# A change to a kernel

A Trainium2 kernel in raw Bass. Each change is traced through the code before it is run; then its result is given, and at the end why.

## The inputs

From the reference program:

~~~python
kernel_name = 'mk_adj_preln_d2_adj_r2_5f3689'
~~~

The reference program's inputs, by name, type and shape:

~~~text
x: float32 [4096, 128]
adj: float32 [4096, 4096]
L0_gnn_weight: float32 [128, 128]
L0_gnn_bias: float32 [128]
L1_gnn_context: float32 [4096, 256]
L1_gnn_W_common: float32 [128, 256]
L1_gnn_w_left: float32 [128]
L1_gnn_b_left: float32 []
L1_gnn_w_right: float32 [128]
L1_gnn_b_right: float32 []
~~~

## The kernel

This version passes the check below. Parts that the changes do not touch are left out, as marked.

~~~python
import math
from contextlib import ExitStack
import concourse.bass as bass
from concourse import mybir
F32 = mybir.dt.float32
F16 = mybir.dt.float16
BF16 = mybir.dt.bfloat16
I8 = mybir.dt.int8
ALU = mybir.AluOpType
ACT = mybir.ActivationFunctionType
AX_X = mybir.AxisListType.X
RMAX = bass.bass_isa.ReduceOp.max
P = 128
Q = 32
NQ = P // Q
L = 4
CH = L * P
XSLOTS = 4
HB = 2
HALVES = L // HB
TSLOTS = 4
XT_AHEAD = 4
BESIDE = 8
STORE_AT, LOAD_AT = 4, 7
LOW, HIGH = range(NQ // 2), range(NQ // 2, NQ)
MIN_NORM2 = 1e-30
MAX_NORM = 1.0 - 1e-5
ARTANH_RIM = 6.103033822758835
ARTANH_CLIP = 1.0 - 1e-7
LN_EPS = 1e-5
SLOPE = 0.2
SCALE = 4096.0
class Steps:
    def __init__(self, eng, sem, base=0):
        self.eng, self.sem, self.base, self.n = eng, sem, base, 0
    def __call__(self, ins):
        self.n += 1
        ins.then_inc(self.sem, 1)
        self.eng.wait_ge(self.sem, self.base + self.n)
def bass_two_graph_layers(nc, x, adj, weight, bias, context, w_common, w_left, b_left, w_right, b_right, out):
    N, D = x.shape
    C = context.shape[1]
    NK = N // P
    NC = N // CH
    TH = NC * HALVES
    GW = 2 * D + 2
    assert D == P and NC % 2 == 0 and NC >= 4 and w_common.shape == (P, C)
    with ExitStack() as ctx:
        def sb(name, shape, dt):
            return ctx.enter_context(nc.sbuf_tensor(name, shape, dt))
        def sem(name):
            return ctx.enter_context(nc.semaphore(name))
        mask = sb("mask", [P, NC, NK, CH], I8)
        h2_room = sb("h2_room", [P, NK * D * 4], I8)
        XT_BYTES = NK * D * 4
        phase_1_bytes = XT_BYTES + XSLOTS * CH * L * 4 + TSLOTS * CH * 4
        phase_2_bytes = 2 * NK * GW * 2 + 3 * 2 * L * CH * 2
        room = sb("room", [P, max(phase_1_bytes, phase_2_bytes) + CH * 4], I8)
        relu_u = sb("relu_u", [P, L, D], F32)
        xk = sb("xk", [P, L, D], F32)
        ident = sb("ident", [P, P], F32)
        r_col = sb("r_col", [P, NK], F32)
        factors = sb("factors", [P, 4, NK], F32)
        a_col, b_col, s1_col, s0_col = (factors[:, n, :] for n in range(4))
        post = sb("post", [P, 64], F32)
        stats = sb("stats", [P, L, 6], F32)
        mv = sb("mv", [P, L, 2], F32)
        powers = sb("powers", [P, 2 * L], F32)
        constants = sb("constants", [P, 3], F32)
        def view(tensor, offset, shape, dt):
            size = {F32: 4, F16: 2, BF16: 2}[dt]
            n = 1
            for s in shape:
                n *= s
            v = tensor[:, offset:offset + n * size].bitcast(dt)
            if len(shape) == 2:
                v = v.rearrange("p (a b) -> p a b", a=shape[0])
            if len(shape) == 3:
                v = v.rearrange("p (a b c) -> p a b c", a=shape[0], b=shape[1])
            return v
        o = 0
        xt = view(room, o, [NK, D], F32)
        o += NK * D * 4
        loaded = view(room, o, [XSLOTS, L * NQ, L * Q], F32)
        o += XSLOTS * CH * L * 4
        turned = view(room, o, [TSLOTS, CH], F32)
        o = room.shape[1] - CH * 4
        support_T = view(room, o, [CH], F32)
        half_slot = L * CH * 2
        nl_at = XT_BYTES
        assert nl_at == 4 * half_slot and (NC - XSLOTS) % XSLOTS == 0
        nl_even = view(room, nl_at, [CH], F32)
        o = nl_at + CH * 4
        G = [None, None]
# ... lines 95 to 113 left out
        def tmp(shape):
            n = 4
            for d in shape:
                n *= d
            place[0] -= n
            assert place[0] >= NK * CH
            return view(scratch, place[0], shape, F32)
# ... lines 121 to 128 left out
        def products_in(t):
            return t.rearrange("p k d -> p (k d)")[:, 0:BESIDE * C].rearrange("p (k c) -> p k c", c=C)
# ... lines 131 to 133 left out
        def late(shape):
            nonlocal spare_at
            at = spare_at
            spare_at += math.prod(shape) * 4
            assert spare_at <= NK * D * 4
            return view(h2_room, at, shape, F32)
# ... lines 140 to 142 left out
        ps = ctx.enter_context(nc.psum_tensor("ps", [P, 8, 512], F32))
# ... lines 144 to 148 left out
        nl_dram = nc.dram_tensor("neg_left", (NK, P), F32, kind="Internal").ap()
        top_dram = nc.dram_tensor("top_right", (P, 1), F32, kind="Internal").ap()
        weights_in, context_weights_in = sem("weights_in"), sem("context_weights_in")
        x_in_sem, cx_in = [sem(f"x_loaded_{l}") for l in range(L)], [sem(f"context_loaded_{l}") for l in range(L)]
        zeroed, ident_made, powers_made = sem("ident_zeroed"), sem("ident_made"), sem("powers_made")
        adj_in = [sem(f"adj_loaded_{s}") for s in range(XSLOTS)]
        block_turned, block_multiplied, half_signed = sem("block_turned"), sem("block_multiplied"), sem("half_signed")
        dve_step, pool_step, weight_heads, weights_summed = (sem("dve_step"), sem("pool_step"), sem("weight_heads"),
                                                            sem("weights_summed"))
# ... lines 158 to 161 left out
                                                          sem("h_ready"))
        hT_turned, hT_copied, h_squared = sem("hT_turned"), sem("hT_copied"), sem("h_squared")
        mx_done, mx_squared, mx_copied = sem("mx_done"), sem("mx_squared"), sem("mx_copied")
        roots_asked, roots_done = sem("roots_asked"), sem("roots_done")
        act_asked, act_done = sem("act_asked"), sem("act_done")
        tangent_scales, fb_ready, xt_ready = sem("tangent_scales"), sem("fb_ready"), sem("xt_ready")
        v_made, v_copied = sem("v_made"), sem("v_copied")
        beside_step, nl_stored, factors_ready = sem("beside_step"), sem("nl_stored"), sem("factors_ready")
        r_ready, top_ready = sem("r_ready"), sem("top_ready")
        neg_ready, neg_turned = sem("neg_ready"), sem("neg_turned")
        top_stored, top_loaded = sem("top_stored"), sem("top_loaded")
        exponents_ready, exponentials_done = sem("exponents_ready"), sem("exponentials_done")
        post_step = sem("post_step")
        support_copied, support_turned = sem("support_copied"), sem("support_turned")
        relu_ready, u_squared, relu_squared = sem("relu_ready"), sem("u_squared"), sem("relu_squared")
        sums_ready, norms_ready = sem("sums_ready"), sem("norms_ready")
        shrunk_ready, tanh_ready = sem("shrunk_ready"), sem("tanh_ready")
        xk_loaded, x1_ready, x1_stored = sem("xk_loaded"), sem("x1_ready"), sem("x1_stored")
        var_ready, norm2_ready, h2_ready = sem("var_ready"), sem("norm2_ready"), sem("h2_ready")
        nl_loaded = [sem("nl_loaded_even"), sem("nl_loaded_odd")]
        weight_cols = sem("weight_cols")
        head_ready, rest_ready, rest0_ready = sem("head_ready"), sem("rest_ready"), sem("rest0_ready")
        edges_ready, signs_ready, compared, coded = (sem("edges_ready"), sem("signs_ready"), sem("compared"),
                                                     sem("coded"))
        parts_ready, parts_used = sem("parts_ready"), sem("parts_used")
        rows_summed, neg_scaled, rows_taken = sem("rows_summed"), sem("neg_scaled"), sem("rows_taken")
        recip_ready, summed_read, final_step = sem("recip_ready"), sem("summed_read"), sem("final_step")
        y_relu, rest0_scaled, head0_ready = sem("y_relu"), sem("rest0_scaled"), sem("head0_ready")
        x1_loaded, y_ready, out_stored = sem("x1_loaded"), sem("y_ready"), sem("out_stored")
        def nodes(t):
            return t.rearrange("(s b l q) d -> s b q l d", b=NQ, l=L, q=Q)
        x_n, out_n = nodes(x), nodes(out)
        x_l, cx_l = (t.rearrange("(s b l q) d -> l b q s d", b=NQ, l=L, q=Q) for t in (x, context))
        adj_n = adj.rearrange("(s r p) (g b j) -> s g b p r j", r=CH // Q, p=Q, b=NQ, j=L * Q)
        def pick(view_, c):
            if isinstance(c, int):
                return view_[c]
            v = view_[bass.ds(c, 1)]
            names = "abdefg"[:len(v.shape) - 1]
            return v.rearrange(f"z {' '.join(names)} -> (z {names[0]}) {' '.join(names[1:])}")
        def chunked(eng, chunk):
            chunk(0, 0)
            chunk(1, 1)
            with eng.Fori(1, NC // 2) as pair:
                chunk(pair * 2, 0)
                chunk(pair * 2 + 1, 1)
        def cols(t, start, n):
            return t[:, start:start + n] if isinstance(start, int) else t[:, bass.ds(start, n)]
        def nl_count(c, parity):
            if isinstance(c, int):
                return 16 * (c // 2 + 1)
            return c * 8 + (8 if parity else 16)
        def slot(c, g):
            return g % 3 if isinstance(c, int) and c == 0 else (3, 4, 0, 1)[g % 4]
        def compared_by_dve(c, g):
            return L if isinstance(c, int) and c == 0 and g == 0 else HB
        def by_l(t, l, j=None):
            v = t.rearrange("p (s l) d -> p l s d", l=L)[:, l]
            return v if j is None else v[:, j * L:(j + 1) * L]
        def cols_l(t, l, j=None):
            v = t.rearrange("p (s l) -> p l s", l=L)[:, l]
            return v if j is None else v[:, j * L:(j + 1) * L]
        groups = [(u // 2, u % 2, [L * s + u // 2 for s in range(L * (u % 2), L * (u % 2) + L)])
                  for u in range(NK // L)]
        NG = len(groups)
        assert NK // L // 2 == L
        def store_x1(eng, p, blocks):
            eng.wait_ge(x1_ready, p + 1)
            for b in blocks:
                eng.dma_start(out_n[p, b], xk[b * Q:(b + 1) * Q]).then_inc(x1_stored, 16)
        def load_x(eng, p, blocks):
            if p:
                eng.wait_ge(x1_stored, p * (16 * NQ))
                eng.wait_ge(h2_ready, p)
            for b in blocks:
                eng.dma_start(xk[b * Q:(b + 1) * Q], x_n[p, b]).then_inc(xk_loaded, 16)
        block = ctx.enter_context(nc.Block())
        @block.sync
        def _(sp):
            def load_nodes(t, src, into, blocks):
                for l in range(L):
                    for b in blocks:
                        sp.dma_start(by_l(t, l)[b * Q:(b + 1) * Q], src[l, b]).then_inc(into[l], 16)
            load_nodes(x_in, x_l, x_in_sem, LOW)
            for l in range(L):
                sp.wait_ge(x_in_sem[l], 16 * NQ)
            def load(c):
                for g in range(NC):
                    first_tiles = c == 0 and g < XSLOTS
                    if not first_tiles:
                        sp.wait_ge(half_signed, c * TH + HALVES * (g - XSLOTS + 1))
                    for b in (0, 2, 1, 3) if first_tiles else LOW:
                        sp.dma_start(loaded[b * Q:(b + 1) * Q, g % XSLOTS], adj_n[c, g, b]).then_inc(
                            adj_in[g % XSLOTS], 16)
                    if c == 0 and g == XSLOTS - 1:
                        load_nodes(cx, cx_l, cx_in, range(NQ))
                    if g == STORE_AT and c >= 2:
                        store_x1(sp, c - 2, LOW)
                    if g == LOAD_AT and c >= 1:
                        load_x(sp, c - 1, LOW)
            def neg_left_row(c, parity):
                sp.dma_start(nl[parity], (nl_dram[c * L:(c + 1) * L] if isinstance(c, int) else
                                          nl_dram[bass.ds(c * L, L)]).rearrange("(a l) p -> a (l p)", a=1)
                             .broadcast_to([P, CH])).then_inc(nl_loaded[parity], 16)
            for c in range(NC):
                load(c)
            sp.wait_ge(nl_stored, 16 * NQ)
            sp.wait_ge(block_turned, NC * NK - (XSLOTS - 1) * L)
            neg_left_row(0, 0)
            store_x1(sp, NC - 2, range(NQ))
            load_x(sp, NC - 1, range(NQ))
            def rows_out(p):
                os = pick(out_n, p)
                for b in range(NQ):
                    sp.dma_start(x1k[b * Q:(b + 1) * Q], os[b]).then_inc(x1_loaded, 16)
                sp.wait_ge(y_ready, p + 1)
                for b in range(NQ):
                    sp.dma_start(os[b], y[b * Q:(b + 1) * Q]).then_inc(out_stored, 16)
            def chunk_of_phase_2(c, parity):
                sp.wait_ge(parts_ready, c * NC - NC)
                neg_left_row(c, parity)
                rows_out(c - 2)
            store_x1(sp, NC - 1, range(NQ))
            neg_left_row(1, 1)
            sp.wait_ge(x1_stored, NC * 16 * NQ)
            sp.wait_ge(rest_ready, NK)
            sp.wait_ge(rest0_ready, NC)
            with sp.Fori(1, NC // 2) as pair:
                chunk_of_phase_2(pair * 2, 0)
                chunk_of_phase_2(pair * 2 + 1, 1)
            rows_out(NC - 2)
            for b in range(NQ):
                sp.dma_start(x1k[b * Q:(b + 1) * Q], out_n[NC - 1, b]).then_inc(x1_loaded, 16)
            for l in range(0, L, 2):
                sp.wait_ge(y_ready, NC + l // 2)
                for b in range(NQ):
                    sp.dma_start(out_n[NC - 1, b][:, l:l + 2], y[b * Q:(b + 1) * Q, l:l + 2]).then_inc(out_stored, 16)
            sp.wait_ge(out_stored, (NC + 1) * 16 * NQ)
        @block.gpsimd
        def _(pool):
            for n, value in enumerate((SLOPE, SCALE, 0.0)):
                nc.gpsimd.memset(constants[:, n:n + 1], value)
            nc.gpsimd.memset(powers[:, 0:L], -0.5)
            nc.gpsimd.memset(powers[:, L:2 * L], 0.5).then_inc(powers_made, 1)
            nc.gpsimd.memset(ident[:], 0.0).then_inc(zeroed, 1)
            pool.wait_ge(zeroed, 1)
            nc.gpsimd.affine_select(out=ident[:], in_=ident[:], compare_op=ALU.not_equal, fill=1.0, base=0,
                                    pattern=[[-1, P]], channel_multiplier=1).then_inc(ident_made, 1)
            pool.dma_start(Wc, w_common).then_inc(context_weights_in, 16)
            for n, w in enumerate((w_left, w_right)):
                pool.dma_start(wlr[:, n:n + 1], w.rearrange("(d a) -> d a", a=1)).then_inc(context_weights_in, 16)
            for n, w in enumerate((b_left, b_right)):
                pool.dma_start(wlr[:, 2 + n:3 + n], w.broadcast_to([P, 1])).then_inc(context_weights_in, 16)
            pool.wait_ge(powers_made, 1)
            inv_root, root = (powers[:, n:n + 1] for n in (0, L))
            def power(dst, src, exponent):
                n = src.shape[1]
                return nc.gpsimd.tensor_tensor(dst, src, exponent.broadcast_to([P, n]), ALU.pow)
            def square_h(u):
                l, j, ks = groups[u]
                pool.wait_ge(h_ready, L * (u + 1))
                nc.gpsimd.tensor_tensor(by_l(x_in, l, j), by_l(h, l, j), by_l(h, l, j), ALU.mult).then_inc(h_squared, 1)
            for l in range(L):
                pool.wait_ge(var0_ready, l + 1)
                power(cols_l(sv[:, 2, :], l), cols_l(sv[:, 0, :], l), inv_root).then_inc(rstd0_ready, 1)
                if l == 0:
                    pool.wait_ge(bias_summed, 1)
                    power(post[:, 1:2], post[:, 0:1], root)
                    power(post[:, 3:4], post[:, 0:1], inv_root).then_inc(bias_powers, 1)
                if 0 < l < L - 1:
                    square_h(l - 1)
            for u in range(NG + 1):
                if L - 2 <= u < NG:
                    square_h(u)
                if u >= 2 and u % 2 == 0:
                    l, j, ks = groups[u - 2]
                    pool.wait_ge(mx_copied, u - 1)
                    pool.wait_ge(h_squared, u - 1)
                    got = by_l(mx, l, j)[:, :, 0:D]
                    nc.gpsimd.tensor_tensor(by_l(h, l, j), got, got, ALU.mult).then_inc(mx_squared, 1)
            pool.wait_ge(context_weights_in, 16 * 5)
            nc.gpsimd.tensor_copy(w_wide, wlr[:, 0:2].unsqueeze(2).broadcast_to([P, 2, P])).then_inc(w_widened, 1)
            side, tt = Steps(pool, beside_step), nc.gpsimd.tensor_tensor
            def product_of(w, part):
                ks = slice(part * BESIDE, (part + 1) * BESIDE)
                room_of = first_products if part == last_part else products
                side(tt(room_of, cx[:, ks, :], v_rows[:, w, :].unsqueeze(1).broadcast_to([P, BESIDE, C]), ALU.mult))
            def sum_of(w, part):
                ks = slice(part * BESIDE, (part + 1) * BESIDE)
                room_of = first_products if part == last_part else products
                n = C // 2
                while n:
                    dst = room_of[:, :, 0:n] if n > 1 else lr[:, w, ks].unsqueeze(2)
                    side(tt(dst, room_of[:, :, 0:n], room_of[:, :, n:2 * n], ALU.add))
                    n //= 2
            def sums_and_rows():
                tt(r_col[:], lr[:, 1, :], wlr[:, 3:4].broadcast_to([P, NK]), ALU.add).then_inc(r_ready, 1)
                side(tt(lr[:, 0, :], lr[:, 0, :], wlr[:, 2:3].broadcast_to([P, NK]), ALU.add))
                tt(neg_l, constants[:, 2:3].broadcast_to([P, NK]), lr[:, 0, :], ALU.subtract).then_inc(neg_ready, 1)
            def store_largest():
                pool.wait_ge(neg_turned, 1)
                for b in range(NQ):
                    pool.dma_start(nl_dram[:, b * Q:(b + 1) * Q], neg_rows[b * Q:(b + 1) * Q]).then_inc(nl_stored, 16)
                pool.wait_ge(top_ready, 1)
                pool.dma_start(top_dram, extreme[:, 0:1]).then_inc(top_stored, 16)
            def everyones_largest():
                pool.wait_ge(top_stored, 16)
                pool.dma_start(top_row, top_dram.rearrange("p a -> a p").broadcast_to([P, P])).then_inc(top_loaded, 16)
            def exponents():
                pool.wait_ge(top_ready, 2)
                R = extreme[:, 1:2].broadcast_to([P, NK])
                side(tt(a_col, lr[:, 0, :], R, ALU.add))
                side(tt(s1_col, r_col[:], R, ALU.subtract))
                side(tt(b_col, a_col, constants[:, 0:1].broadcast_to([P, NK]), ALU.mult))
                side(tt(s0_col, s1_col, constants[:, 0:1].broadcast_to([P, NK]), ALU.mult))
                nc.gpsimd.tensor_scalar(lr[:, 0, :], a_col, 0.0, None, ALU.max)
                side(nc.gpsimd.tensor_scalar(neg_l, a_col, 0.0, SLOPE, ALU.min, ALU.mult))
                side(tt(lr[:, 0, :], lr[:, 0, :], neg_l, ALU.add))
                tt(a_col, a_col, lr[:, 0, :], ALU.subtract).then_inc(exponents_ready, 1)
                tt(b_col, b_col, lr[:, 0, :], ALU.subtract).then_inc(exponents_ready, 1)
            def scaled_weights():
                pool.wait_ge(exponentials_done, 1)
                two = factors[:, 2:4, :].rearrange("p a k -> p (a k)")
                tt(two, two, constants[:, 1:2].broadcast_to([P, 2 * NK]), ALU.mult).then_inc(factors_ready, 1)
            part_order = [last_part] + list(range(last_part))
            turns = [(w, part) for part in part_order for w in range(2)]
            def beside(n):
                w, part = turns[n // 2] if n < 2 * len(turns) else (None, None)
                if part is not None:
                    product_of(w, part) if n % 2 == 0 else sum_of(w, part)
                elif n == 2 * len(turns):
                    sums_and_rows()
                elif n == 2 * len(turns) + 1:
                    store_largest()
                elif n == 2 * len(turns) + 2:
                    everyones_largest()
                elif n == 2 * len(turns) + 3:
                    exponents()
            def shrink(p):
                UI, RN, F, VN = (post[:, a:a + L] for a in (8, 12, 20, 24))
                pool.wait_ge(sums_ready, p + 1)
                chain = Steps(pool, post_step, p * POOL_POST)
                chain(tt(post[:, 8:16], post[:, 0:8], powers[:], ALU.pow))
                chain(nc.gpsimd.tensor_scalar(F, UI, ARTANH_RIM, 1.0, ALU.mult, ALU.min))
                tt(VN, F, RN, ALU.mult).then_inc(shrunk_ready, 1)
                chain(tt(post[:, 16:20], post[:, 4:8], powers[:, 0:L], ALU.pow))
            def residual(p):
                INV, TH_, TF, CO = (post[:, a:a + L] for a in (16, 28, 32, 56))
                pool.wait_ge(tanh_ready, p + 1)
                chain = Steps(pool, post_step, p * POOL_POST + 3)
                chain(nc.gpsimd.tensor_scalar(TF, TH_, MAX_NORM, None, ALU.min))
                chain(tt(CO, TF, INV, ALU.mult))
                chain(tt(relu_u[:], relu_u[:], CO.unsqueeze(2).broadcast_to([P, L, D]), ALU.mult))
                pool.wait_ge(xk_loaded, p * (16 * NQ) + 16 * NQ)
                tt(xk[:], relu_u[:], xk[:], ALU.add).then_inc(x1_ready, 1)
            def affine(p):
                pool.wait_ge(var_ready, p + 1)
                chain = Steps(pool, post_step, p * POOL_POST + 6)
                nc.gpsimd.tensor_scalar(post[:, 44:48], mv[:, :, 0], -1.0, None, ALU.mult)
                chain(tt(post[:, 48:52], post[:, 40:44], powers[:, 0:L], ALU.pow))
                tt(post[:, 36:40], post[:, 44:48], post[:, 48:52], ALU.mult).then_inc(norm2_ready, 1)
            POOL_POST = 7
            pool.wait_ge(v_copied, 1)
            for l in range(L):
                pool.wait_ge(cx_in[l], 16 * NQ)
            pool.wait_ge(xt_ready, NK)
            beside(0)
            beside(1)
            for p in range(NC - 1):
                shrink(p)
                beside(3 * p + 2)
                if p == NC - 2:
                    scaled_weights()
                residual(p)
                beside(3 * p + 3)
                affine(p)
                beside(3 * p + 4)
            pool.wait_ge(weight_cols, 1)
            for g in range(NC):
                ks, place_of = (slice(n * L, n * L + L) for n in (g, (g - 1) % NC))
                scaled, head, rest = h2[:, place_of, :], G[0][:, ks, 0:D], G[0][:, ks, D:2 * D]
                pool.wait_ge(h2_ready, g + 1)
                if g:
                    pool.wait_ge(rest_ready, g * L)
                weight_0 = s0_col[:, ks].unsqueeze(2).broadcast_to([P, L, D])
                nc.gpsimd.tensor_tensor(scaled, h2[:, ks, :], weight_0, ALU.mult).then_inc(rest0_scaled, 1)
                nc.gpsimd.tensor_tensor(head, h2[:, ks, :], weight_0, ALU.mult).then_inc(head0_ready, 1)
                pool.wait_ge(rest0_scaled, g + 1)
                pool.wait_ge(head0_ready, g + 1)
                nc.gpsimd.tensor_tensor(rest, scaled, head, ALU.subtract).then_inc(rest0_ready, 1)
                if g == 1:
                    shrink(NC - 1)
                if g == 2:
                    residual(NC - 1)
                if g == 4:
                    affine(NC - 1)
            def last_steps(c, parity):
                step = Steps(pool, pool_step, c)
                pool.wait_ge(recip_ready, c + 1)
                if not (isinstance(c, int) and c == 0):
                    pool.wait_ge(out_stored, c * (16 * NQ))
                step(nc.gpsimd.tensor_tensor(y, summed[:, :, 0:D], summed[:, :, D:2 * D], ALU.add))
                ins = nc.gpsimd.tensor_tensor(y, y, post[:, 52:52 + L].unsqueeze(2).broadcast_to([P, L, D]), ALU.mult)
                ins.then_inc(summed_read, 1)
                pool.wait_ge(y_relu, c + 1)
                pool.wait_ge(x1_loaded, c * (16 * NQ) + 16 * NQ)
                nc.gpsimd.tensor_tensor(y, y, x1k, ALU.add).then_inc(y_ready, 1)
            last_steps(0, 0)
            last_steps(1, 1)
            with pool.Fori(1, NC // 2 - 1) as pair:
                last_steps(pair * 2, 0)
                last_steps(pair * 2 + 1, 1)
            last_steps(NC - 2, 0)
        @block.tensor
        def _(pe):
            pe.wait_ge(ident_made, 1)
            pe.wait_ge(weights_in, 16 * 3)
            pe.transpose(ps_W[:, 0:P], W_in, ident[:]).then_inc(small_turned, 1)
            pe.wait_ge(bias_ready, 1)
            pe.matmul(ps_W[:, P:P + 1], W_in, hb_colv, start=True, stop=True).then_inc(small_turned, 1)
            for u in range(NG + 1):
                if u < NG:
                    pe.wait_ge(h_ready, L * (u + 1))
                    if u >= 2:
                        pe.wait_ge(hT_copied, u - 1)
                    for n, k in enumerate(groups[u][2]):
                        mm = pe.transpose(ps_hT[u % 2][:, n * P:(n + 1) * P], h[:, k, :], ident[:])
                    mm.then_inc(hT_turned, 1)
                if u >= 1:
                    t = u - 1
                    pe.wait_ge(hT_copied, t + 1)
                    if t == 0:
                        pe.wait_ge(wt_copied, 1)
                    if t >= 2:
                        pe.wait_ge(mx_copied, t - 1)
                    for n, k in enumerate(groups[t][2]):
                        lhs = hT[:, t % 2, n * P:(n + 1) * P]
                        mm = pe.matmul(ps_mx[t % 2][:, n // 2, n % 2, :], lhs, WT, start=True, stop=True)
                    mm.then_inc(mx_done, 1)
            pe.wait_ge(w_widened, 1)
            for w in range(2):
                mm = pe.matmul(ps_v[:, w * C:(w + 1) * C], w_wide[:, w, :], Wc, start=True, stop=True)
            mm.then_inc(v_made, 1)
            def turn_support(p):
                pe.wait_ge(support_copied, p + 1)
                if not (isinstance(p, int) and p == 0):
                    pe.wait_ge(relu_ready, p)
                    pe.wait_ge(u_squared, p)
                for l in range(L):
                    mm = pe.transpose(support[:, l, :], support_T[:, l * P:(l + 1) * P], ident[:])
                mm.then_inc(support_turned, 1)
            def product(c, parity):
                number = isinstance(c, int)
                if not number or c >= 2:
                    pe.wait_ge(support_copied, c - 1)
                for k in range(NK):
                    pe.wait_ge(block_turned, c * NK + k + 1)
                    if number and c == 0:
                        pe.wait_ge(xt_ready, k + 1)
                    pe.matmul(acc[parity], xt[:, k, :], turned[:, k % TSLOTS, :],
                              start=(k == 0), stop=(k == NK - 1)).then_inc(block_multiplied, 1)
                    if k == 2 and not (number and c == 0):
                        turn_support(c - 1)
# ... lines 525 to 552 left out
        def _(act):
            def load_x_high(l):
                for b in HIGH:
                    act.dma_start(by_l(x_in, l)[b * Q:(b + 1) * Q], x_l[l, b]).then_inc(x_in_sem[l], 16)
            load_x_high(0)
# ... lines 558 to 560 left out
            def load_high(rows, g):
                for b in HIGH:
                    act.dma_start(loaded[b * Q:(b + 1) * Q, g % XSLOTS], rows[g, b]).then_inc(adj_in[g % XSLOTS], 16)
            for l in range(1, L):
                load_x_high(l)
            def copy_hT(u):
                act.wait_ge(hT_turned, u + 1)
                if u >= 2:
                    act.wait_ge(mx_done, u - 1)
                nc.scalar.activation(hT[:, u % 2, :], ps_hT[u % 2], ACT.Copy).then_inc(hT_copied, 1)
            def copy_mx(u):
                l, j, ks = groups[u]
                act.wait_ge(mx_done, u + 1)
                nc.scalar.activation(by_l(mx, l, j).rearrange("p (n a) d -> p n a d", a=2), ps_mx[u % 2],
                                     ACT.Copy).then_inc(mx_copied, 1)
# ... lines 576 to 600 left out
                nc.scalar.activation(sv[:, row:row + rows, :], sv[:, row:row + rows, :], fn).then_inc(done, 1)
                if n == 0:
                    act.wait_ge(v_made, 1)
                    nc.scalar.activation(v_rows.rearrange("p a b -> p (a b)"), ps_v, ACT.Copy).then_inc(v_copied, 1)
            def bias_part(k):
                if k >= XT_AHEAD:
                    act.wait_ge(xt_ready, k - XT_AHEAD + 1)
                nc.scalar.activation(fb[:, k % XT_AHEAD, :], hb, ACT.Copy, scale=sv[:, 14, k:k + 1]).then_inc(
                    fb_ready, 1)
            act.wait_ge(tangent_scales, 1)
            for k in range(XT_AHEAD):
                bias_part(k)
            def post_steps(p):
                row = p * L
                def copy():
                    act.wait_ge(block_multiplied, p * NK + NK)
                    if not (isinstance(p, int) and p == 0):
                        act.wait_ge(support_turned, p)
                    nc.scalar.activation(support_T[:], acc_of[0], ACT.Copy).then_inc(support_copied, 1)
                def squares():
                    act.wait_ge(relu_ready, p + 1)
                    nc.scalar.activation(sq1, support, ACT.Square).then_inc(u_squared, 1)
                    nc.scalar.activation(sq2, relu_u[:], ACT.Square).then_inc(relu_squared, 1)
                def tanh():
                    act.wait_ge(shrunk_ready, p + 1)
                    nc.scalar.activation(post[:, 28:32], post[:, 24:28], ACT.Tanh).then_inc(tanh_ready, 1)
                def normed():
                    act.wait_ge(norm2_ready, p + 1)
                    if isinstance(p, int) and p == NC - 1:
                        act.wait_ge(rest0_ready, 1)
                    for l in range(L):
                        dst = (h2[:, row + l, :] if isinstance(p, int) else
                               h2[:, bass.ds(row + l, 1), :].rearrange("p o d -> p (o d)"))
                        ins = nc.scalar.activation(dst, xk[:, l, :], ACT.Relu, bias=post[:, 36 + l:37 + l],
                                                   scale=post[:, 48 + l:49 + l])
                    ins.then_inc(h2_ready, 1)
                return copy, squares, tanh, normed
            acc_of = [None]
            def signs(c, parity):
                number = isinstance(c, int)
                acc_of[0] = acc[1 - parity]
                steps = {}
                if c >= 1:
                    copy, squares, tanh, _ = post_steps(c - 1)
                    steps = {0: copy, 4: squares, 9: tanh}
                if c >= 2:
                    steps[2] = post_steps(c - 2)[3]
                if c == NC - 1:
                    steps[7] = exponentials
                mc = mask[:, c] if number else mask[:, bass.ds(c, 1)].rearrange("p o k i -> p (o k) i")
                for half in range(TH):
                    act.wait_ge(block_turned, c * NK + HB * (half + 1))
                    slots = half % HALVES * HB
                    nc.scalar.activation(mc[:, half * HB:(half + 1) * HB, :], turned[:, slots:slots + HB, :],
                                         ACT.Sign).then_inc(half_signed, 1)
                    if number and c == 0:
                        for k in range(XT_AHEAD + half * HB, min(NK, XT_AHEAD + (half + 1) * HB)):
                            bias_part(k)
                    if half in steps:
                        steps[half]()
                    if half % HALVES == HALVES - 1:
                        tile = half // HALVES + XSLOTS
                        if tile < NC:
                            load_high(adj_n[c], tile)
                        elif c < NC - 1:
                            load_high(adj_n[c + 1], tile - NC)
                        if tile == STORE_AT and c >= 2:
                            store_x1(act, c - 2, HIGH)
                        if tile == LOAD_AT and c >= 1:
                            load_x(act, c - 1, HIGH)
            def exponentials():
                act.wait_ge(exponents_ready, 2)
                every = factors[:].rearrange("p a k -> p (a k)")
                nc.scalar.activation(every, every, ACT.Exp).then_inc(exponentials_done, 1)
            for c in range(NC):
                signs(c, c % 2)
            acc_of[0] = acc[1]
            last_copy, last_squares, last_tanh, last_normed = post_steps(NC - 1)
            last_copy()
            post_steps(NC - 2)[3]()
            act.wait_ge(half_signed, NC * TH)
            def heads(g):
                act.wait_ge(h2_ready, g + 1)
                for k in range(g * L, g * L + L):
                    nc.scalar.activation(G[1][:, k, 0:D], h2[:, k, :], ACT.Copy,
                                         scale=s1_col[:, k:k + 1]).then_inc(head_ready, 1)
            def edges(c, parity):
                number = isinstance(c, int)
                mc = mask[:, c] if number else mask[:, bass.ds(c, 1)].rearrange("p o k i -> p (o k) i")
                for g in range(NC):
                    if number and c == 0 and g:
                        heads(g)
                    if number and c == 0:
                        if g >= 3:
                            act.wait_ge(parts_used, g - 2)
                    elif number and c == 1 and g < 2:
                        act.wait_ge(edges_ready, NC)
                    elif g == 3:
                        act.wait_ge(rows_summed, c * L)
                    else:
                        act.wait_ge(parts_used, c * (NC - 1) + g - 3 if g > 3 else
                                    c * (NC - 1) - (NC - 1) + g + 5)
                    nc.scalar.activation(neg[slot(c, g)], mc[:, g * L:(g + 1) * L, :], ACT.Relu,
                                         scale=4.0).then_inc(edges_ready, 1)
                    if g == (1 if number else 2) and not (number and c == 0):
                        scale_rows(c - 1)
                    if g == 0:
                        act.wait_ge(nl_loaded[parity], nl_count(c, parity))
                    ins = None
                    for kk in range(compared_by_dve(c, g), L):
                        k = g * L + kk
                        ins = nc.scalar.activation(pos[slot(c, g)][:, kk, :], nl[parity], ACT.Sign, scale=-1.0,
                                                   bias=r_col[:, k:k + 1])
                    if ins is not None:
                        ins.then_inc(signs_ready, 1)
                    if number and c == 0 and g == 0:
                        heads(g)
                        last_squares()
                    if number and c == 0 and g == 2:
                        last_tanh()
                    if number and c == 0 and g == 6:
                        last_normed()
                    if g == NC // 2 and not (number and c == 0):
                        relu_rows(c - 1)
            def relu_rows(p):
                act.wait_ge(summed_read, p + 1)
                nc.scalar.activation(y, y, ACT.Relu).then_inc(y_relu, 1)
            def scale_rows(p):
                for t in range(L):
                    act.wait_ge(rows_summed, p * L + t + 1)
                    if not (isinstance(p, int) and p == 0 and t < 2):
                        act.wait_ge(rows_taken, p * L + t - 1)
                    nc.scalar.activation(neg_part[:, t % 2, :], ps[:, 2 * t, 0:GW], ACT.Copy,
                                         scale=cols(b_col, p * L + t, 1)).then_inc(neg_scaled, 1)
            chunked(act, edges)
            scale_rows(NC - 1)
        @block.vector
        def _(dve):
            v = nc.vector
            step = Steps(dve, dve_step)
            def affine0(l):
                dve.wait_ge(rstd0_ready, l + 1)
                v.scalar_tensor_tensor(out=cols_l(sv[:, 3, :], l), in0=by_l(mv0, l)[:, :, 0], scalar=-1.0,
                                       in1=cols_l(sv[:, 2, :], l), op0=ALU.mult, op1=ALU.mult).then_inc(
                    affine_ready, 1)
            for l in range(L):
                dve.wait_ge(x_in_sem[l], 16 * NQ)
                ks = range(l, NK, L)
                for k in ks:
# ... lines 750 to 773 left out
            def turn_block(c, k):
                g, l = k // L, k % L
                if l == 0:
                    dve.wait_ge(adj_in[g % XSLOTS], c * (16 * NQ * NC // XSLOTS) + 16 * NQ * (g // XSLOTS + 1))
                if not (isinstance(c, int) and c == 0 and k < TSLOTS):
                    dve.wait_ge(block_multiplied, c * NK + k - TSLOTS + 1)
                    if k % HB == 0:
                        dve.wait_ge(half_signed, c * TH + (k - TSLOTS) // HB + 1)
                v.transpose(
                    turned[:, k % TSLOTS, :].rearrange("p (l b i) -> p b l i", l=L, b=NQ),
                    loaded[:, g % XSLOTS, :, l * Q:(l + 1) * Q].rearrange("p (b l) q -> p b l q", b=NQ)).then_inc(
                    block_turned, 1)
            for u in range(NG + 2):
                if u < NG:
# ... lines 788 to 804 left out
            MB = mx[:, :, D]
# ... lines 806 to 832 left out
            XY = sv[:, 16, :]
            step(v.tensor_tensor(XY, P1, MB, ALU.mult))
            step(v.tensor_scalar(XY, XY, 2.0, 1.0, ALU.mult, ALU.add))
            A, B, DEN = sv[:, 17, :], sv[:, 18, :], sv[:, 19, :]
# ... lines 837 to 858 left out
            def tangent(k):
                dve.wait_ge(fb_ready, k + 1)
                v.scalar_tensor_tensor(out=xt[:, k, :], in0=mx[:, k, 0:D], scalar=T1[:, k:k + 1],
                                       in1=fb[:, k % XT_AHEAD, :], op0=ALU.mult, op1=ALU.add).then_inc(xt_ready, 1)
            POST = 3
            def post_steps(p):
                first = isinstance(p, int) and p == 0
                chain = Steps(dve, dve_step, p * POST + step.n)
                def relu():
                    dve.wait_ge(support_turned, p + 1)
                    if not first:
                        dve.wait_ge(x1_ready, p)
                    v.tensor_scalar(relu_u[:], support, 0.0, None, ALU.max).then_inc(relu_ready, 1)
                def sums_u():
                    dve.wait_ge(u_squared, p + 1)
                    v.reduce_sum(post[:, 0:4], sq1, AX_X)
                def sums_relu():
                    dve.wait_ge(relu_squared, p + 1)
                    chain(v.reduce_sum(post[:, 4:8], sq2, AX_X))
                    v.tensor_scalar(post[:, 0:8], post[:, 0:8], MIN_NORM2, None, ALU.max).then_inc(sums_ready, 1)
                def spread(ls):
                    if ls[0] == 0:
                        dve.wait_ge(x1_ready, p + 1)
                    for l in ls:
                        ins = v.bn_stats(stats[:, l, :], xk[:, l, :])
                    if ls[-1] == L - 1:
                        chain(ins)
                def variance():
                    v.memset(post[:, 61:62], 0.0)
                    for l in range(L):
                        ins = v.bn_aggr(mv[:, l, :], stats[:, l, :])
                    chain(ins)
                    v.tensor_scalar(post[:, 40:44], mv[:, :, 1], LN_EPS, None, ALU.add).then_inc(var_ready, 1)
# ... lines 892 to 914 left out
            def compare(c, parity, g):
                if isinstance(c, int) and c == 0 and g == 0:
                    dve.wait_ge(block_multiplied, (NC - 1) * NK + NK // 2)
                    dve.wait_ge(nl_loaded[0], 16)
                else:
                    dve.wait_ge(edges_ready, c * NC + g + 1)
                for kk in range(compared_by_dve(c, g)):
                    k = g * L + kk
                    ins = v.tensor_scalar(pos[slot(c, g)][:, kk, :], nl[parity], r_col[:, k:k + 1], -1.0,
                                          ALU.is_le, ALU.add)
                ins.then_inc(compared, 1)
            compare(0, 0, 0)
            dve.wait_ge(block_multiplied, NC * NK)
            dve.wait_ge(half_signed, NC * TH)
            dve.wait_ge(factors_ready, 1)
            for w, s_col in ((0, s0_col), (1, s1_col)):
# ... lines 931 to 937 left out
            def rests(g, part):
                first = g * L + part * HB if g else 0
                for k in range(first, g * L + (part + 1) * HB) if g or part else ():
                    dve.wait_ge(head_ready, k + 1)
                    v.scalar_tensor_tensor(out=G[1][:, k, D:2 * D], in0=h2[:, k, :], scalar=s1_col[:, k:k + 1],
                                           in1=G[1][:, k, 0:D], op0=ALU.mult, op1=ALU.subtract).then_inc(
                        rest_ready, 1)
# ... lines 945 to 977 left out
            def take(p, t):
                if t == 0 and not (isinstance(p, int) and p == 0):
                    dve.wait_ge(summed_read, p)
                dve.wait_ge(neg_scaled, p * L + t + 1)
                v.scalar_tensor_tensor(out=summed[:, t, :], in0=ps[:, 2 * t + 1, 0:GW],
                                       scalar=cols(a_col, p * L + t, 1), in1=neg_part[:, t % 2, :],
                                       op0=ALU.mult, op1=ALU.add).then_inc(rows_taken, 1)
            def take_rows(p):
                for t in range(L):
                    take(p, t)
                dve.wait_ge(rows_taken, p * L + L)
                v.tensor_tensor(post[:, 56:60], summed[:, :, 2 * D], summed[:, :, 2 * D + 1], ALU.add).then_inc(
                    weights_summed, 1)
                dve.wait_ge(weights_summed, p + 1)
                v.reciprocal(post[:, 52:56], post[:, 56:60]).then_inc(recip_ready, 1)
            chunked(dve, split)
            final = Steps(dve, final_step)
            for l in range(0, L, 2):
                take(NC - 1, l)
                take(NC - 1, l + 1)
                if l == 0:
                    dve.wait_ge(out_stored, (NC - 1) * (16 * NQ))
                two = slice(l, l + 2)
                dve.wait_ge(rows_taken, (NC - 1) * L + l + 2)
# ... lines 1002 to 1006 left out
                final(ins)
                dve.wait_ge(x1_loaded, NC * (16 * NQ))
                v.tensor_tensor(y[:, two], y[:, two], x1k[:, two], ALU.add).then_inc(y_ready, 1)
_INS = ['x', 'adj', 'L0_gnn_weight', 'L0_gnn_bias', 'L1_gnn_context', 'L1_gnn_W_common', 'L1_gnn_w_left',
        'L1_gnn_b_left', 'L1_gnn_w_right', 'L1_gnn_b_right']
_OUTS = [((4096, 128), 'float32')]
def kernel(**inputs):
# ... lines 1014 to 1019 left out
    for name in _INS:
# ... lines 1021 to 1024 left out
        args.append(nc.dram_tensor(f"in_{name}_dram", a.shape, _mybir.dt.from_np(a.dtype), kind="ExternalInput").ap())
    for i, (shape, dtype) in enumerate(_OUTS):
        dt = _mybir.dt.from_np(_np.dtype(dtype))
        args.append(nc.dram_tensor(f"out_{i}_dram", shape, dt, kind="ExternalOutput").ap())
# ... lines 1029 to 1032 left out
~~~

## The check

Each version is built for the chip and then run in the instruction-level simulator with its race detector on. The run must end, and the outputs must be finite and agree with the reference within bounds. A version can fail by a data race, a semaphore race, a deadlock, NaN or inf, wrong values, a read of memory that it has not written, or a refusal by the build. The simulator fills memory that was never written with NaN and refuses most reads of bytes that still belong to an earlier tile. The race detector takes semaphore waits and drains, with what follows from them, as order. Queue order serves between TensorE's matmuls and transposes, except in the row-tile case below; on another engine it does not order a compute instruction's write after an earlier compute instruction's read, whatever the distance. It also counts as data races, when nothing orders them, two engines on one PSUM bank and 32-partition quadrant, reads included; two matmuls from different row tiles of one tiling mode into one bank and quadrant; and two Pool instructions in which different Q7 cores both read or both write the same 16 partitions, the cores being counted from each operand's start partition. A wait on an engine's compute instruction covers its earlier compute instructions. Most reads of SBUF or PSUM bytes last written under another tensor's name are refused, padding included.

## Change 1, to the kernel above

~~~diff
--- before.py
+++ after.py
@@ -21,7 +21,6 @@
 TSLOTS = 4
 XT_AHEAD = 4
 BESIDE = 8
-STORE_AT, LOAD_AT = 4, 7
 LOW, HIGH = range(NQ // 2), range(NQ // 2, NQ)
 MIN_NORM2 = 1e-30
 MAX_NORM = 1.0 - 1e-5
@@ -225,16 +224,6 @@
                   for u in range(NK // L)]
         NG = len(groups)
         assert NK // L // 2 == L
-        def store_x1(eng, p, blocks):
-            eng.wait_ge(x1_ready, p + 1)
-            for b in blocks:
-                eng.dma_start(out_n[p, b], xk[b * Q:(b + 1) * Q]).then_inc(x1_stored, 16)
-        def load_x(eng, p, blocks):
-            if p:
-                eng.wait_ge(x1_stored, p * (16 * NQ))
-                eng.wait_ge(h2_ready, p)
-            for b in blocks:
-                eng.dma_start(xk[b * Q:(b + 1) * Q], x_n[p, b]).then_inc(xk_loaded, 16)
         block = ctx.enter_context(nc.Block())
         @block.sync
         def _(sp):
@@ -249,16 +238,12 @@
                 for g in range(NC):
                     first_tiles = c == 0 and g < XSLOTS
                     if not first_tiles:
-                        sp.wait_ge(half_signed, c * TH + HALVES * (g - XSLOTS + 1))
+                        sp.wait_ge(block_turned, c * NK + L * (g - XSLOTS + 1))
                     for b in (0, 2, 1, 3) if first_tiles else LOW:
                         sp.dma_start(loaded[b * Q:(b + 1) * Q, g % XSLOTS], adj_n[c, g, b]).then_inc(
                             adj_in[g % XSLOTS], 16)
                     if c == 0 and g == XSLOTS - 1:
                         load_nodes(cx, cx_l, cx_in, range(NQ))
-                    if g == STORE_AT and c >= 2:
-                        store_x1(sp, c - 2, LOW)
-                    if g == LOAD_AT and c >= 1:
-                        load_x(sp, c - 1, LOW)
             def neg_left_row(c, parity):
                 sp.dma_start(nl[parity], (nl_dram[c * L:(c + 1) * L] if isinstance(c, int) else
                                           nl_dram[bass.ds(c * L, L)]).rearrange("(a l) p -> a (l p)", a=1)
@@ -268,8 +253,6 @@
             sp.wait_ge(nl_stored, 16 * NQ)
             sp.wait_ge(block_turned, NC * NK - (XSLOTS - 1) * L)
             neg_left_row(0, 0)
-            store_x1(sp, NC - 2, range(NQ))
-            load_x(sp, NC - 1, range(NQ))
             def rows_out(p):
                 os = pick(out_n, p)
                 for b in range(NQ):
@@ -281,7 +264,6 @@
                 sp.wait_ge(parts_ready, c * NC - NC)
                 neg_left_row(c, parity)
                 rows_out(c - 2)
-            store_x1(sp, NC - 1, range(NQ))
             neg_left_row(1, 1)
             sp.wait_ge(x1_stored, NC * 16 * NQ)
             sp.wait_ge(rest_ready, NK)
@@ -421,6 +403,17 @@
                 chain(tt(post[:, 48:52], post[:, 40:44], powers[:, 0:L], ALU.pow))
                 tt(post[:, 36:40], post[:, 44:48], post[:, 48:52], ALU.mult).then_inc(norm2_ready, 1)
             POOL_POST = 7
+            def store_x1(p):
+                pool.wait_ge(x1_ready, p + 1)
+                for b in range(NQ):
+                    pool.dma_start(out_n[p, b], xk[b * Q:(b + 1) * Q]).then_inc(x1_stored, 16)
+            def load_x(p):
+                if p:
+                    pool.wait_ge(x1_stored, p * (16 * NQ))
+                    pool.wait_ge(h2_ready, p)
+                for b in range(NQ):
+                    pool.dma_start(xk[b * Q:(b + 1) * Q], x_n[p, b]).then_inc(xk_loaded, 16)
+            load_x(0)
             pool.wait_ge(v_copied, 1)
             for l in range(L):
                 pool.wait_ge(cx_in[l], 16 * NQ)
@@ -433,9 +426,11 @@
                 if p == NC - 2:
                     scaled_weights()
                 residual(p)
+                store_x1(p)
                 beside(3 * p + 3)
                 affine(p)
                 beside(3 * p + 4)
+                load_x(p + 1)
             pool.wait_ge(weight_cols, 1)
             for g in range(NC):
                 ks, place_of = (slice(n * L, n * L + L) for n in (g, (g - 1) % NC))
@@ -453,6 +448,7 @@
                     shrink(NC - 1)
                 if g == 2:
                     residual(NC - 1)
+                    store_x1(NC - 1)
                 if g == 4:
                     affine(NC - 1)
             def last_steps(c, parity):
@@ -664,10 +660,6 @@
                             load_high(adj_n[c], tile)
                         elif c < NC - 1:
                             load_high(adj_n[c + 1], tile - NC)
-                        if tile == STORE_AT and c >= 2:
-                            store_x1(act, c - 2, HIGH)
-                        if tile == LOAD_AT and c >= 1:
-                            load_x(act, c - 1, HIGH)
             def exponentials():
                 act.wait_ge(exponents_ready, 2)
                 every = factors[:].rearrange("p a k -> p (a k)")
~~~

### Trace

1. Hunks in order.
 - `STORE_AT, LOAD_AT` goes.
 - The shared `store_x1` and `load_x` helpers go.
 - In SP's `load(c)`, the wait before refilling a `loaded` slot changes from `half_signed` to `block_turned`, and the `xk` stores and loads go.
 - After SP's loop, `store_x1(sp, NC - 2, ...)` and `load_x(sp, NC - 1, ...)` go.
 - `store_x1(sp, NC - 1, range(NQ))` before `neg_left_row(1, 1)` goes.
 - Pool gains its own `store_x1` and `load_x`, with `load_x(0)`, a store after each `residual(p)`, `load_x(p + 1)` at the end of each trip, and `store_x1(NC - 1)` at g == 2.
 - ACT loses its HIGH halves.
 - Semaphores concerned: `half_signed`, `block_turned`, `x1_ready`, `h2_ready`, `x1_stored`, `xk_loaded`.

2. Sizes: N=4096 and D=128, so NK=32, CH=512, NC=8, TH=16 (HALVES=2), GW=258.

3. Is the new slot wait late enough? Slot `g % XSLOTS` is read only by `v.transpose(...)`, which increments `block_turned`. For c=0, g=4 the wait is 4*(4-3)=4: tile 0's four blocks are turned. For c=1, g=0 it is 32+4*(-3)=20: five tiles are turned, tile 4 included, which used slot 0. For c=7, g=7 it is 224+16=240: tile 59 is done, slot 3. Each count names exactly the tile being replaced.

4. Can an early refill satisfy an older `adj_in` wait? DVE waits for `adj_in` at l == 0 before turning a tile, and SP's refill follows the fourth turn of that tile. ACT's `load_high` follows the sign of the same tile's last half, which itself waits for `block_turned`. No increment of the next round can precede the old wait.

5. Pool's DMA counts. Each store is four DMAs, 64 on `x1_stored`, as before with two LOW and two HIGH. `load_x(p)` waits for p*64 and `h2_ready` p. `residual(p)` waits for `xk_loaded` (p+1)*64. SP's final `x1_stored` wait is 8*64=512, and stores for p=0..6 plus p=7 supply it. The operands are plain float32 copies between SBUF and DRAM, legal from the Pool queue.

6. Is `xk` protected when reloaded? `load_x(p+1)` waits for the store's full count and for `h2_ready` p+1, which follows `normed`'s read of `xk[:, l, :]`. `normed` waits for `norm2_ready`, behind `var_ready`, behind `bn_stats` of `xk`. The Trainium skill says that queue order does not order two DMAs, and the full semaphore count here does. `load_x(0)` now runs early; whether a preparatory buffer lies under `xk` is in lines left out, so nothing is claimed there.

7. Does Pool's blocking make a cycle? After p=0, Pool waits for h2_ready ≥ 1, set by ACT in `signs(2)`, `steps[2]`; that needs `norm2_ready` 1 from `affine(0)`, already issued. At p=5, `beside(19)` (turns has 8 entries, 2*8+3=19, `exponents`) precedes `load_x(6)`, so `exponentials` at half 7 of `signs(7)` has its input; `load_x(6)` needs `normed(5)` at half 2, earlier. At p=6, `scaled_weights` waits for half 7, and `load_x(7)` waits for `normed(6)` after `last_copy()`, which depends on `block_multiplied` 256 and not on later Pool work. No cycle appears.

8. Waits removed from SP at its tail. Before the change, `neg_left_row(1, 1)` stood behind `x1_ready` 7, `x1_stored` 448, `h2_ready` 7 and, last, `eng.wait_ge(x1_ready, p + 1)` with p=7, that is x1_ready ≥ 8. Now SP runs `neg_left_row(0, 0)` and then `neg_left_row(1, 1)` behind only `nl_stored` 64 and `block_turned` 256-12=244. `neg_left_row(0, 0)` itself is safe: `nl_even` lies at 16384, in slot 0, and 244 means that tile 60, its last tenant, has been turned.

9. What bytes does `nl[1]` cover? Its definition is left out, so the printed sizes have to tell. It needs CH*4=2048 bytes per partition. The phase 2 room has four half slots, 16384, then `nl_even` 2048, two G tensors 2*32*258*2=33024, and two more half slots 8192: total 59648. The room is max(57344, 57600)+2048=59648, so it is full to the byte. `mask` (131072) is still read by all the edges. `h2_room` holds h2 until `rest_ready` NK and `rest0_ready` NC, which SP waits for only after this row. `xk` is stored and read by `last_normed` after x1_ready 8. Named tensors add up to 131072+16384+59648+2048+2048+512+128+512+256+96+32+32+12=212780 of about 208 KiB, so no separate 2048 bytes fit.

10. By elimination that leaves `relu_u`, [P, 4, 128] float32, exactly 2048 bytes. Its last access is `residual(NC - 1)`: the multiply in place and `tt(xk[:], relu_u[:], xk[:], ALU.add).then_inc(x1_ready, 1)`. The removed x1_ready ≥ 8 is the very wait that this tenant needs, which agrees with the elimination.

11. Following it: with block_turned at 244, chunk 7 is still being multiplied. `relu()` for p=7 needs `support_turned` 8, which needs `last_copy()` after block_multiplied 256. Then DVE writes `relu_u`, ACT squares it in `last_squares`, and Pool scales it. None of these waits for `nl_loaded[1]`, and SP waits for none of them before the DMA. `nl_stored`, raised earlier beside Pool's chain, gives no order with p=7's work. The DMA's write and those accesses are unordered.

12. Other removed neighbours: later `rows_out` still follows `x1_stored` 512, `rest_ready` and `rest0_ready`. ACT's removed calls gated nothing else that was found; `load_high` keeps its sign order.

13. Weighing: the slot wait and Pool's handshakes hold. The lost x1_ready ≥ 8 ahead of `neg_left_row(1, 1)` leaves a 2048-byte row written over storage still in use for the last chunk. The location is inferred from the space budget, which is the main uncertainty. The forecast is a data race on `relu_u`, reported ahead of any wrong value.

Verdict before the run: it fails with a data race (chance of passing: 15 in 100).

### Result

The version failed with a data race.

~~~text
RaceCondition: Single-core race (core 0)
READ(relu_u) without proper synchronization with prior op WRITE(relu_u) that updates nl_loaded_odd to 16, but this READ only waited on nl_loaded_odd >= 0. The prior op is SDMA packets on HWDGE queue of SP (qSPDynamicHW) engines 0,1,2,3,4,5,6,7,8,9,10,11,12,13,14,15 (#161 on engine 0).
Prior Instruction I-279 :  SP DMACopy out=[dt.float32@relu_u_set:[[512, 128], [1, 512]]] in=[dt.float32@neg_left_set+512:[[0, 128], [1, 512]]] queue=qSPDynamicHW mode=Copy oob_is_err=True cce_op=AluOpType.bypass single_packet=False ant_dge_precooked=True  update:S[nl_loaded_odd]+=16
Current Instruction I-851 :  PL TensorTensor wait:S[post_step]>=47 out=[dt.float32@relu_u_set:[[512, 128], [1, 512]]] in=[dt.float32@relu_u_set:[[512, 128], [1, 512]], dt.float32@post_set+56:[[64, 128], [1, 4], [0, 128]]] op=AluOpType.mult  update:S[post_step]++1
~~~

## Trying a fix

Step 11 found it, with steps 8 to 10. I-279 is `neg_left_row(1, 1)`, writing `relu_u`. I-851 waits for `post_step` 47 = 6*7+3+2, so it is the multiply of `residual(6)`, one chunk earlier. The row needs `x1_ready` at NC again, covering both chunks.

~~~diff
--- before.py
+++ after.py
@@ -265,4 +265,5 @@
                 neg_left_row(c, parity)
                 rows_out(c - 2)
+            sp.wait_ge(x1_ready, NC)
             neg_left_row(1, 1)
             sp.wait_ge(x1_stored, NC * 16 * NQ)
~~~

`x1_ready` 8 comes from the add that reads `relu_u` last, after `last_squares` and Pool's multiply, so the row follows all of them. The same wait stood there before the change. Pool reaches it through `load_x(7)` and g == 2 without needing `nl_loaded[1]`, so no cycle appears. No bytes or counts change. What remains is a hidden fault: a left-out tenant of `xk` that meets Pool's earlier loads, though the run had passed `load_x(0)` unharmed. Chance of passing: 88 in 100.

The patched version passed the check.

The pass confirms that SP's wait for x1_ready 8 suffices for the check; the patched version was not run on a chip. It cures the fault and keeps all of Pool's `xk` traffic. It gives up only SP's early issue of the odd row, which was the race itself. Moving `neg_left_row(1, 1)` below `sp.wait_ge(x1_stored, NC * 16 * NQ)` would order it too, but later, behind the last store.

## Why change 1 failed

The deciding rule, from the message, is that the two accesses need a semaphore path. Before the change it came from the `eng.wait_ge(x1_ready, p + 1)` inside SP's last two `store_x1` calls: the count of 7 already put the row after the reported multiply of `residual(6)`, and the count of 8 put it after chunk 7's accesses too. A chip would likely be harmed (not run): the row overwrites live activations, or chunk 7's relu overwrites the row. The Trainium skill's page "DMA: Bandwidth & Descriptors" says that DMA engines do not wait on semaphores: any wait is made by the issuing sequencer before dispatch, so this one has to stand on SP ahead of the row.

The trace in hindsight. Steps 8 to 10 decided it: the lost x1_ready ≥ 8, then `relu_u` by elimination, since 212780 bytes of about 208 KiB leave far less than 2048. What steps 11 and 13 say of the last chunk holds, but they leave out the chunk before it: the reported access belongs to chunk 6, since the same access of chunk 7 would wait for `post_step` 54.

The message settles where the left-out definition puts the odd row. The patched version has the rest of the change unaltered, so the questions of the early `load_x(0)`, of the `block_turned` slot wait and of a cycle through Pool are closed for the check.

To carry over. When DMAs move from one queue to another, list the waits that went with them and check each later instruction left on the old queue, above all a DMA whose destination shares storage with a buffer still in use.
